# A change to a kernel

A Trainium2 kernel in raw Bass. Each change is traced through the code before it is run; then its result is given, and at the end why.

## The inputs

The reference program's inputs, by name, type and shape:

~~~text
x: float32 [4, 1024, 256]
ctx_768: float32 [4, 64, 192]
mask_BxS2_bk0: bool [4, 64]
L0_attn_W_charge: float32 [1, 256]
L0_attn_b_charge: float32 [1]
L0_attn_W_shell: float32 [64, 256]
L0_attn_b_shell: float32 [64]
L0_attn_omega: float32 [32, 64]
L0_attn_rff_bias: float32 [32]
L0_attn_W_combine: float32 [64, 320]
L0_attn_W_v: float32 [256, 256]
L0_attn_b_v: float32 [256]
L0_attn_W_out: float32 [256, 256]
L0_attn_b_out: float32 [256]
L0_attn_log_temp: float32 []
L0_xattn_W_q: float32 [256, 512]
L0_xattn_W_k: float32 [192, 512]
L0_xattn_W_v: float32 [192, 512]
L0_xattn_W_o: float32 [512, 256]
L0_xattn_b_o: float32 [256]
L0_ffn_Wr: float32 [256, 8]
L0_ffn_br: float32 [8]
L0_ffn_W1: float32 [8, 256, 1024]
L0_ffn_b1: float32 [8, 1024]
L0_ffn_W2: float32 [8, 1024, 256]
L0_ffn_b2: float32 [8, 256]
L1_attn_w_q: float32 [16, 64, 256]
L1_attn_w_k: float32 [16, 64, 256]
L1_attn_w_v: float32 [16, 64, 256]
L1_attn_w_o: float32 [256, 1024]
L1_xattn_Wq: float32 [256, 256]
L1_xattn_bq: float32 [256]
L1_xattn_Wkv: float32 [512, 192]
L1_xattn_bkv: float32 [512]
L1_xattn_Wo: float32 [256, 256]
L1_xattn_bo: float32 [256]
L1_ffn_w_gate: float32 [1024, 256]
L1_ffn_w_up: float32 [1024, 256]
L1_ffn_w_down: float32 [256, 1024]
~~~

## The kernel

This version passes the check below. Parts that the changes do not touch are left out, as marked.

~~~python
from contextlib import ExitStack
import math
import concourse.bass as bass
from concourse import mybir
P = 128
B, T, D = 4, 1024, 256
NT = T // P
DC = D // P
HALF = 512
CTX, CK = 192, 64
SHELL, RFF, ORDERS, COMB = 64, 32, 5, 64
FF = 1024
FC = FF // P
EXPERTS = 8
XH0, XD0 = 8, 64
XH1, XD1 = 16, 16
# ... lines 17 to 22 stand in the diff
TWO_PI_HI = 6.28125
TWO_PI_LO = 2.0 * math.pi - 6.28125
PI_BELOW = 3.1415925
EPS = 1e-5
F32 = mybir.dt.float32
F32R = mybir.dt.float32r
BF16 = mybir.dt.bfloat16
F16 = mybir.dt.float16
# ... lines 31 to 38 left out
def decoder_kernel(nc, a, out):
    ctx = ExitStack()
    with ctx:
        def sb(name, shape, dt=F32, stack=ctx):
            return stack.enter_context(nc.sbuf_tensor(name, shape, dt))
        def sem(name):
            return ctx.enter_context(nc.semaphore(name))
# ... lines 46 to 48 left out
        xTh = sb("xTh", [P, DC, T], F32R)
        xTl = sb("xTl", [P, DC, T], F32R)
        idf = sb("idf", [P, P])
# ... lines 52 to 88 left out
        br = sb("br", [1, EXPERTS])
# ... lines 90 to 96 left out
        nv = sb("nv", [P, NT])
        nt1 = sb("nt1", [P, NT])
        ctxT = sb("ctxT", [P, 2, CK])
        mrow4 = sb("mrow4", [1, CK // 4], I32)
        mrow = sb("mrow", [1, XH0 * CK], BF16)
        sums = sb("sums", [P, 4])
# ... lines 103 to 108 stand in the diff
                made = {n: phase.enter_context(nc.sbuf_tensor(n, s, d)) for n, s, d in names_shapes}
            return made
        S = arena([
            ("s_wsh", [P, DC, 66], F32), ("s_om", [SHELL, P], F32), ("s_wc", [SHELL, ORDERS, COMB], F32),
            ("s_wv", [P, DC, D], F32), ("s_wo", [P, DC, D], F32), ("s_bv", [P, DC], F32), ("s_bo", [P, D], F32),
            ("s_bvb", [P, DC, P], F32), ("s_lt", [P, 1], F32), ("s_t", [P, 4], F32),
            ("s_iota", [P, T], I32), ("s_dist", [P, T], F32),
            ("s_g", [P, 2048], F32), ("s_u", [P, 2048], F32), ("s_d", [P, 2048], F32),
            ("s_q", [P, 2048], F32), ("s_abs", [P, 4], F32), ("s_i8", [P, 8], F32)])
        A = arena([
            ("a_sh", [P, NT, 66], F32), ("a_sq", [P, NT, SHELL], F32), ("a_ss", [P, NT], F32),
            ("a_rn", [P, NT], F32), ("a_shn", [P, NT, P], F32),
            ("a_shTh", [SHELL, T], F32R), ("a_shTl", [SHELL, T], F32R),
            ("a_p", [SHELL, T], F32), ("a_k", [SHELL, T], F32), ("a_r", [SHELL, T], F32), ("a_phs", [SHELL, T], F32),
            ("a_phh", [SHELL, T], F32R), ("a_phl", [SHELL, T], F32R),
            ("a_y", [P, NT, ORDERS * COMB], F32), ("a_acc", [P, NT, COMB], F32), ("a_phi", [P, NT, P], F32),
            ("a_q", [P, NT], F32), ("a_v", [P, NT, D], F32),
            ("a_qs", [P, T], F32R), ("a_k1", [P, T], F32R), ("a_k2", [P, T], F32R),
            ("a_sm", [P, 2, T], F32), ("a_pe", [P, 2, T], F32), ("a_pt", [P, 2, T], F32)])
        X = arena([
            ("c_kT", [P, 4, CK], F32), ("c_vT", [P, 4, CK], F32),
            ("c_kB", [P, 4, P], F32), ("c_vB", [P, 4, P], F32), ("c_kC", [P, 2, HALF], F32), ("c_vC", [P, 2, HALF], F32),
# ... lines 131 to 136 left out
        M = arena([
# ... lines 138 to 141 left out
            ("m_h", [P, 2, HALF], F32),
            ("m_hh", [P, FC, HALF], F32R), ("m_hl", [P, FC, HALF], F32R)])
        L = arena([
            ("l_w", [P, 3, DC, P], F32), ("l_wh", [P, 3, DC, P], F32R), ("l_wl", [P, 3, DC, P], F32R),
            ("l_q0", [P, T], F32R), ("l_q1", [P, T], F32R),
# ... lines 147 to 153 stand in the diff
            ("g_t", [P, NT, D], F32), ("g_xq", [P, NT, D], BF16), ("g_xT", [P, DC, T], BF16),
            ("g_g", [P, 2, FF], F32), ("g_h", [P, 2, FF], F32), ("g_r", [P, 2, FF], F32), ("g_hq", [P, 2, FF], BF16),
            ("g_hT", [P, 2, FF], BF16), ("g_hm", [P, NT], F32), ("g_hs", [P, NT], F32), ("g_hi", [P, NT], F32)])
        s_w = sem("s_w")
        s_wq = sem("s_wq")
        s_qa = sem("s_qa")
        s_qs = sem("s_qs")
        s_gc = sem("s_gc")
        s_sa = sem("s_sa")
        s_sv = sem("s_sv")
        s_sp = sem("s_sp")
        s_xin = sem("s_xin")
        s_ctx = sem("s_ctx")
        s_xu = sem("s_xu")
        s_xb = sem("s_xb")
        s_out = sem("s_out")
        s_used = sem("s_used")
        s_xn = sem("s_xn")
        s_tr = sem("s_tr")
        s_hi = sem("s_hi")
        s_lo = sem("s_lo")
# ... lines 175 to 178 left out
        def f32(ap):
            return ap.bitcast(F32)
# ... lines 181 to 197 left out
        def ln_step(v, b, n, src, k):
# ... lines 199 to 203 left out
            else:
                v.wait_ge(s_xu, b * (NPH * NT) + (n - 1) * NT + k + 1)
# ... lines 206 to 209 left out
            lo = min(group)
# ... lines 211 to 216 left out
            for t in group:
                v.tensor_scalar(xn[:, t, :], src[:, t, :], ag[:, t, 0:1], rsd[:, t:t + 1],
                                ALU.subtract, ALU.mult).then_inc(s_xn, 1)
# ... lines 220 to 223 left out
        def ln_pe(pe, b, n, groups=range(NG)):
            for g in groups:
                pe.wait_ge(s_xn, b * (NPH * NT) + n * NT + 2 * g + 2)
# ... lines 227 to 235 left out
        def ln_group(n, g):
            bank = ps[:, 6 + g % 2, :].rearrange("p (c t) -> p c t", c=DC)
            first = min(ln_order(n)[2 * g:2 * g + 2])
# ... lines 239 to 269 left out
        def att_pe(pe, at, bl, base, q, k1, k2, val, hooks={}):
# ... lines 271 to 303 left out
            def pv(k):
# ... lines 305 to 326 left out
        def att_a(s, at, bl, base, src, hooks={}):
            n_bl = len(bl)
            def exp(k):
# ... lines 330 to 335 left out
                ins = s.activation(at.pe_[:, k % 2, 0:n], src(k)[:, 0:n], ACT.Exp, bias=nmax[:, k % 2:k % 2 + 1],
                                   accum_out=sums[:, k % 2:k % 2 + 1])
# ... lines 338 to 442 left out
                last.then_inc(a_sem["pt"], 1)
            pe.wait_ge(a_sem["qs"], b * 2 + 2)
# ... lines 445 to 449 left out
        def a_a(s, b):
# ... lines 451 to 467 left out
            for t in range(NT):
                s.wait_ge(a_sem["y"], b * NT + t + 1)
                s.copy(A["a_y"][:, t, :], ps[:, Y_BANKS[t % 4], 0:ORDERS * COMB]).then_inc(a_sem["ya"], 1)
            for g in range(2):
                cols = slice(g * HALF, (g + 1) * HALF)
                s.wait_ge(a_sem["pt"], b * 2 + g + 1)
                s.copy(A["a_k1"][:, cols], ps[:, 4 + g, :]).then_inc(a_sem["k1"], 1)
            s.wait_ge(a_sem["k1"], b * 2 + 2)
            s.copy(A["a_qs"][0:64, :], f32(A["a_k1"][0:64, :])).then_inc(a_sem["qs"], 1)
# ... lines 477 to 479 left out
        def a_v(v, b):
# ... lines 481 to 495 left out
            for g in range(2):
                cols = slice(g * HALF, (g + 1) * HALF)
                v.wait_ge(a_sem["sth"], b * 2 + g + 1)
                v.tensor_tensor(A["a_shTl"][:, cols], ps[0:SHELL, 4 + g, :], f32(A["a_shTh"][:, cols]),
                                ALU.subtract).then_inc(a_sem["stl"], 1)
# ... lines 501 to 515 left out
            for g in range(2):
                cols = slice(g * HALF, (g + 1) * HALF)
                v.wait_ge(a_sem["phh"], b * 2 + g + 1)
                v.tensor_tensor(A["a_phl"][:, cols], A["a_phs"][:, cols], f32(A["a_phh"][:, cols]), ALU.subtract).then_inc(a_sem["ph"], 1)
# ... lines 520 to 530 left out
            for g in range(2):
                cols = slice(g * HALF, (g + 1) * HALF)
                v.wait_ge(a_sem["k1"], b * 2 + g + 1)
                v.tensor_tensor(A["a_k2"][:, cols], ps[:, 4 + g, :], f32(A["a_k1"][:, cols]), ALU.subtract)
            v.drain()
            v.tensor_copy(A["a_qs"][64:128, :], f32(A["a_k2"][64:128, :])).then_inc(a_sem["qs"], 1)
# ... lines 537 to 540 left out
            def rows_scaled(k, i, n):
                v.tensor_tensor(A["a_sm"][:, k % 2, 0:n], banks_of(k)[:, 0:n], decay[:, T - n:T], ALU.mult).then_inc(AT0.s["soft"], 1)
                v.wait_ge(AT0.s["soft"], b * len(bl0) + k + 1)
                return A["a_sm"][:, k % 2, 0:n]
            def finish(k, h, i, o, r):
                v.scalar_tensor_tensor(out=x[:, i, :], in0=o, scalar=r, in1=x[:, i, :], op0=ALU.mult, op1=ALU.add).then_inc(s_xu, 1)
# ... lines 547 to 550 left out
        class Cross:
            def __init__(self, name, n, heads, hd, kv_bank, m_bank, u_bank):
                self.n, self.h, self.hd = n, heads, hd
                self.kv_bank, self.m_bank, self.u_bank = kv_bank, m_bank, u_bank
                self.hpc = P // hd
                self.nc_ = heads // self.hpc
                self.W = heads * CK
# ... lines 558 to 565 stand in the diff
            if cr is C0:
                return x0_wq, x0_wk, x0_wv, x0_wo, X["c_kB"], X["c_vB"], blk0
            return x1_wq, x1_wk, x1_wv, x1_wo, X["c_kC"], X["c_vC"], blk1
        def x_pe_kv(pe, cr, b):
            _, wk, wv, _, _, _, _ = cross_w(cr)
# ... lines 571 to 576 left out
            last.then_inc(cr.s["kv"], 1)
        def x_pe_m(pe, cr, b):
            wq, _, _, _, kB, _, _ = cross_w(cr)
            q = cr.s
            pe.wait_ge(q["bd"], b * 2 + 2)
            cw = cr.hpc * CK
            for dc in range(DC):
                for c in range(cr.nc_):
                    col = c * cw
                    o = ps[:, cr.m_bank + dc * cr.nb + col // HALF, col % HALF:col % HALF + cw]
                    last = pe.matmul(o, wq[:, c, dc * P:(dc + 1) * P], kB[:, c, 0:cw], start=True, stop=True)
            last.then_inc(q["m"], 1)
        def x_pe_bias(pe, cr, b):
            _, _, _, _, kB, _, _ = cross_w(cr)
            for c in range(2):
                last = pe.matmul(ps[:, c, :], x1_bqb[:, c, :], kB[:, c, :], start=True, stop=True)
            last.then_inc(cr.s["br"], 1)
        def x_pe_u(pe, cr, b):
            _, _, _, wo, _, vB, _ = cross_w(cr)
# ... lines 596 to 607 left out
        def x_a_m(s, cr, b):
# ... lines 609 to 611 left out
            s.activation(X["c_mh"][:, :, 0:cr.W], x_m_ps(cr), ACT.Copy, scale=sc).then_inc(q["mh"], 1)
            if cr is C1:
                s.wait_ge(q["br"], b + 1)
                s.activation(X["c_bh"][:], ps[:, 0:2, :].rearrange("p a w -> p (a w)"), ACT.Copy, scale=sc).then_inc(q["bh"], 1)
        def x_a_u(s, cr, b):
            s.wait_ge(cr.s["u"], b + 1)
            s.copy(x_u_sb(cr, "c_uh"), x_u_ps(cr)).then_inc(cr.s["uh"], 1)
        def x_kv_ps(cr, j):
            return ps[:, cr.kv_bank + j, 0:cr.nc_ * CK].rearrange("p (c k) -> p c k", k=CK)
        def x_diagonal(eng, cr, b):
            _, _, _, _, kB, vB, blk = cross_w(cr)
            for src, dst in ((X["c_kT"], kB), (X["c_vT"], vB)):
# ... lines 624 to 627 left out
                last.then_inc(cr.s["bd"], 1)
        def x_v_kv(v, cr, b):
            v.wait_ge(cr.s["kv"], b + 1)
# ... lines 631 to 635 left out
        def x_a_kv(s, cr, b):
            s.wait_ge(cr.s["kv"], b + 1)
            s.copy(X["c_kT"][:, 0:cr.nc_, :], x_kv_ps(cr, 0)).then_inc(cr.s["kvT"], 1)
            s.copy(X["c_vT"][:, 0:cr.nc_, :], x_kv_ps(cr, 1)).then_inc(cr.s["kvT"], 1)
        def x_v_m(v, cr, b):
            q = cr.s
            sc = float(cr.hd) ** -0.5
            v.wait_ge(q["mh"], b + 1)
# ... lines 644 to 646 left out
            last.then_inc(q["ml"], 1)
        def x_v_bias(v, cr, b):
            q = cr.s
            sc = float(cr.hd) ** -0.5
            if cr is C1:
                v.wait_ge(q["bh"], b + 1)
# ... lines 653 to 670 left out
        def x_pe(pe, cr, b):
# ... lines 672 to 695 left out
            def pv(t):
# ... lines 697 to 716 left out
        def x_a(s, cr, b):
            q = cr.s
            nb4 = cr.pairs // 4
            def exp(t):
# ... lines 721 to 786 left out
        m_sem = {k: sem(f"m_{k}") for k in
                 ("mean", "meanv", "sc", "idx", "w1a", "w1", "w2", "w1h", "w1l", "w2h", "w2l", "up", "h", "hh", "hl", "dn", "seen")}
        def m_pe(pe, b):
# ... lines 790 to 805 left out
            for hf in range(2):
                cols = slice(hf * HALF, (hf + 1) * HALF)
                for f in range(FC):
                    n = hf * FC + f
                    if n >= 4:
                        pe.wait_ge(m_sem["h"], b * 2 * FC + n - 3)
                    o = ps[:, n % 4, :]
                    fs = slice(f * P, (f + 1) * P)
                    if hf == 0 and f % (FC // 2) == 0:
                        pe.wait_ge(m_sem["w1l"], b * 2 + 2 * f // FC + 1)
                    for c in range(DC):
                        last = mm3(pe, o, M["m_w1h"][:, c, fs], M["m_w1l"][:, c, fs], xTh[:, c, cols], xTl[:, c, cols], c == 0, c == DC - 1)
                    last.then_inc(m_sem["up"], 1)
                if hf == 0:
                    pe.wait_ge(m_sem["w2l"], b + 1)
                pe.wait_ge(m_sem["hl"], b * 2 * FC + (hf + 1) * FC)
                for t in range(4):
                    n = hf * 4 + t
                    if n >= 2:
                        pe.wait_ge(s_xu, b * (NPH * NT) + 2 * NT + n - 1)
# ... lines 826 to 830 left out
                    last.then_inc(m_sem["dn"], 1)
        def m_a(s, b):
            ln_a(s, b, 2)
            for f in range(2):
                if f == 0:
                    s.wait_ge(m_sem["w1a"], b * 16 + 16)
                else:
                    s.wait_ge(m_sem["w1"], b * 48 + 48)
                s.copy(M["m_w1h"][:, :, f * HALF:(f + 1) * HALF], M["m_w1"][:, :, f * HALF:(f + 1) * HALF]).then_inc(m_sem["w1h"], 1)
            s.wait_ge(m_sem["w2"], b * 16 + 16)
            s.copy(M["m_w2h"][:], M["m_w2"][:]).then_inc(m_sem["w2h"], 1)
            for n in range(2 * FC):
                s.wait_ge(m_sem["up"], b * 2 * FC + n + 1)
                if n >= 2:
                    s.wait_ge(m_sem["hl"], b * 2 * FC + n - 1)
                s.activation(M["m_h"][:, n % 2, :], ps[:, n % 4, :], ACT.Relu, bias=M["m_b1"][:, n % FC:n % FC + 1]).then_inc(m_sem["h"], 1)
        def m_v(v, b):
            v.wait_ge(m_sem["mean"], b + 1)
            v.tensor_scalar(M["m_mean"][:], ps[:, 0:2, 0], 1.0 / T, None, ALU.mult).then_inc(m_sem["meanv"], 1)
            v.wait_ge(m_sem["sc"], b + 1)
# ... lines 851 to 854 left out
            v.max_index(M["m_idx"][:], M["m_top"][:], M["m_sc"][:]).then_inc(m_sem["idx"], 1)
            ln_lo(v, b, 2)
            for f in range(2):
                cols = slice(f * HALF, (f + 1) * HALF)
                v.wait_ge(m_sem["w1h"], b * 2 + f + 1)
                v.tensor_tensor(M["m_w1l"][:, :, cols], M["m_w1"][:, :, cols], f32(M["m_w1h"][:, :, cols]), ALU.subtract).then_inc(m_sem["w1l"], 1)
            v.wait_ge(m_sem["w2h"], b + 1)
            v.tensor_tensor(M["m_w2l"][:], M["m_w2"][:], f32(M["m_w2h"][:]), ALU.subtract).then_inc(m_sem["w2l"], 1)
            v.wait_ge(s_xb, b * 4 + 3)
            for n in range(2 * FC):
                v.wait_ge(m_sem["h"], b * 2 * FC + n + 1)
                if n == FC:
                    v.wait_ge(m_sem["dn"], b * NT + 4)
                v.tensor_copy(M["m_hh"][:, n % FC, :], M["m_h"][:, n % 2, :]).then_inc(m_sem["hh"], 1)
                v.wait_ge(m_sem["hh"], b * 2 * FC + n + 1)
                v.tensor_tensor(M["m_hl"][:, n % FC, :], M["m_h"][:, n % 2, :], f32(M["m_hh"][:, n % FC, :]), ALU.subtract).then_inc(m_sem["hl"], 1)
                if n % FC == FC - 1:
                    for t in range(4):
                        k = n // FC * 4 + t
                        v.wait_ge(m_sem["dn"], b * NT + k + 1)
                        v.tensor_tensor(x[:, k, :], x[:, k, :], ps[:, 4 + k % 2, 0:D], ALU.add).then_inc(s_xu, 1)
                        ln_step(v, b, 3, x, k)
        def m_g(g, b):
            g.wait_ge(s_xn, b * (NPH * NT) + 3 * NT)
            g.wait_ge(m_sem["w1"], b * 48 + 48)
            g.tensor_tensor(x[:], x[:], M["m_b2"][:].unsqueeze(1).to_broadcast([P, NT, D]), ALU.add).then_inc(s_xb, 1)
        def m_sp(sp, b):
            sp.wait_ge(m_sem["idx"], b + 1)
            sp.sem_inc(m_sem["seen"], 1)
            e = sp.value_load(M["m_idx"][0:1, 0:1], min_val=0, max_val=EXPERTS - 1)
            sp.dma_start(M["m_w1"][:, :, 0:HALF], a["m_w1"][bass.ds(e, 1), :, 0:HALF].rearrange("o (c p) f -> p (o c) f", p=P)).then_inc(m_sem["w1a"], 16)
            sp.dma_start(M["m_w1"][:, :, HALF:FF], a["m_w1"][bass.ds(e, 1), :, HALF:FF].rearrange("o (c p) f -> p (o c) f", p=P)).then_inc(m_sem["w1"], 16)
            sp.dma_start(M["m_b1"][:], a["m_b1"][bass.ds(e, 1)].rearrange("o p f -> p (o f)")).then_inc(m_sem["w1"], 16)
            sp.dma_start(M["m_b2"][:], a["m_b2"][bass.ds(e, 1)].to_broadcast([P, D])).then_inc(m_sem["w1"], 16)
            sp.dma_start(M["m_w2"][:], a["m_w2"][bass.ds(e, 1)].rearrange("o (c p) f -> p (o c) f", p=P)).then_inc(m_sem["w2"], 16)
        bl1 = [(h, i) for h in range(2) for i in range(NT - 1, -1, -1)]
        NB1 = len(bl1)
        l_sem = {k: sem(f"l_{k}") for k in (
            "w", "wh", "wl",
            "k", "ks", "kh", "kl", "dup0", "dup1",
# ... lines 895 to 918 stand in the diff
                           c == 0, c == DC - 1)
            last.then_inc(done, 1)
        def l_values(pe, g, bank):
            for t in range(4):
                tok = slice((4 * g + t) * P, (4 * g + t + 1) * P)
                for c in range(DC):
                    last = mm3(pe, ps[:, bank, t * P:(t + 1) * P], xTh[:, c, tok], xTl[:, c, tok], L["l_wh"][:, 2, c, :],
                               L["l_wl"][:, 2, c, :], c == 0, c == DC - 1)
            last.then_inc(q_["v"], 1)
        def l_turn_o(pe, g, bank):
            for t in range(4):
                last = pe.transpose(ps[:, bank, t * P:(t + 1) * P], L["l_o"][:, 4 * g + t, :], idf[:])
            last.then_inc(q_["ot"], 1)
        def l_out(pe, g, bank):
            for t in range(2):
                tok = slice((2 * g + t) * P, (2 * g + t + 1) * P)
                last = pe.matmul(ps[:, bank, t * D:(t + 1) * D], L["l_oT"][:, tok], L["l_wo"][:], start=True, stop=True)
            last.then_inc(q_["wo"], 1)
        def l_score(pe, it, k, first=False):
            h, i = bl1[k % NB1]
            n = (i + 1) * P
            pair = it + k // NB1
            if k % NB1 == 0 or k % NB1 == NT:
                pe.wait_ge(q_["ql"], pair * 2 + h + 1)
                pe.wait_ge(q_[f"dup{h}"], pair * 32 + 32)
            if not (first and k < 2):
                pe.wait_ge(q_["exp"], it * NB1 + k - 1)
            s = banks_of(k)
            for c0 in range(0, n, HALF):
                c1 = min(n, c0 + HALF)
                lhs = LQ[h][:, i * P:(i + 1) * P]
# ... lines 950 to 965 stand in the diff
                pe.wait_ge(q_["v3"], it * 2 + 1)
# ... lines 967 to 982 stand in the diff
            n = b * HP
            pe.wait_ge(s_lo, ln_done(b, 3))
            pe.wait_ge(q_["wl"], n + 2)
            for hf in range(2):
                l_proj(pe, 1, hf, 2 + hf, q_["k"])
            for hf in range(2):
# ... lines 989 to 1037 stand in the diff
                    if k > 11:
                        pe.wait_ge(q_["xo"], it * 4 - 3 + k - 11)
                    l_out(pe, k - 11, 6)
        def l_pe_end(pe, b):
            last_pair = b * HP + HP - 1
            pe.wait_ge(q_["o"], last_pair * 2 + 2)
# ... lines 1044 to 1047 left out
            pe.wait_ge(q_["oh"], last_pair * 2 + 2)
            for g in range(4):
                if g == 2:
                    x_pe_m(pe, C1, b)
                if g >= 2:
                    pe.wait_ge(s_xu, b * (NPH * NT) + 3 * NT + 2 * g - 2)
                l_out(pe, g, 7 - g % 2)
            x_pe_bias(pe, C1, b)
# ... lines 1056 to 1077 stand in the diff
        def l_key_upper(s, n, h):
            mine, _ = own(h)
            s.wait_ge(q_["ks"], n * 2 + 2)
            s.copy(LK1[h][mine, :], L["l_ks"][mine, :]).then_inc(q_["kh"], 1)
        def l_query_upper(s, n, h):
            mine, _ = own(h)
            s.wait_ge(q_["qs"], n * 2 + 2)
            s.copy(LQ[h][mine, :], L["l_qs"][mine, :]).then_inc(q_["qh"], 1)
        def l_value_upper(s, n, h):
            s.wait_ge(q_["vs"], n * 2 + 2)
            s.copy(L["l_v"][:, 0, :, h * SD:(h + 1) * SD], L["l_vs"][:, :, h * SD:(h + 1) * SD]).then_inc(q_["v1"], 1)
        def l_stage(s, n, m, hf, bank):
            made, staged = (("k", "ks"), ("q", "qs"), ("v", "vs"))[m]
            s.wait_ge(q_[made], n * 2 + hf + 1)
            if m == 0:
                s.copy(L["l_ks"][:, halves(hf)], ps[:, bank, :]).then_inc(q_[staged], 1)
            elif m == 1:
                s.activation(L["l_qs"][:, halves(hf)], ps[:, bank, :], ACT.Copy, scale=0.125).then_inc(q_[staged], 1)
            else:
                s.copy(L["l_vs"][:, 4 * hf:4 * hf + 4, :].rearrange("p t d -> p (t d)"), ps[:, bank, :]).then_inc(q_[staged], 1)
        def l_a_first(s, b):
            n = b * HP
            l_w_a(s, n)
            for m in range(2):
                for hf in range(2):
                    l_stage(s, n, m, hf, 2 + 2 * m + hf)
                if m == 0:
                    l_key_upper(s, n, 0)
                else:
                    l_query_upper(s, n, 0)
# ... lines 1108 to 1163 stand in the diff
                    s.dma_start(L["l_wo"][:], a["l_wo"][bass.ds(hp, 1)].rearrange("o p d -> p (o d)")).then_inc(q_["wod"], 16)
        def l_a_end(s, b):
            last_pair = b * HP + HP - 1
            for g in range(2):
                l_copy_o(s, last_pair, g, 7 - g)
        def l_max(v, it, k, first=False):
            _, i = bl1[k % NB1]
            v.wait_ge(q_["score"], it * NB1 + k + 1)
            if not (first and k < 2):
# ... lines 1173 to 1192 stand in the diff
        def l_w_v(v, n):
            v.wait_ge(q_["wh"], n + 1)
            v.tensor_tensor(L["l_wl"][:], L["l_w"][:], f32(L["l_wh"][:]), ALU.subtract).then_inc(q_["wl"], 1)
        def l_query_lower(v, n, h):
            mine, other = own(h)
            v.wait_ge(q_["qh"], n * 2 + h + 1)
            v.tensor_tensor(LQ[h][other, :], L["l_qs"][mine, :], f32(LQ[h][mine, :]), ALU.subtract).then_inc(q_["ql"], 1)
# ... lines 1200 to 1229 stand in the diff
            x_v_kv(v, C1, b)
            for t in range(NT):
                if t == NT // 2:
                    x_v_m(v, C1, b)
                v.wait_ge(q_["wo"], last_pair * 4 + t // 2 + 1)
                v.tensor_tensor(x[:, t, :], x[:, t, :], ps[:, 7 - (t // 2) % 2, (t % 2) * D:(t % 2 + 1) * D], ALU.add).then_inc(s_xu, 1)
                ln_step(v, b, 4, x, t)
            v.sem_inc(q_["xo"], 4)
        def l_key_lower(g, n, h):
            mine, _ = own(h)
            g.wait_ge(q_["kh"], n * 2 + h + 1)
            if h == 1:
                g.wait_ge(q_["v3"], n * 2 + 1)
            g.tensor_tensor(LK2[h][mine, :], L["l_ks"][mine, :], f32(LK1[h][mine, :]), ALU.subtract).then_inc(q_["kl"], 1)
        def l_value_lower(g, n, h):
            cols = slice(h * SD, (h + 1) * SD)
            g.wait_ge(q_["v1"], n * 2 + h + 1)
            if h == 1:
                g.wait_ge(q_["kl"], n * 2 + 2)
            g.tensor_tensor(L["l_vr"][:], L["l_vs"][:, :, cols], L["l_v"][:, 0, :, cols], ALU.subtract).then_inc(q_["vr"], 1)
            g.tensor_tensor(L["l_v"][:, 1, :, cols], L["l_vs"][:, :, cols], L["l_v"][:, 0, :, cols], ALU.subtract).then_inc(q_["v2"], 1)
            g.wait_ge(q_["vr"], n * 2 + h + 1)
            g.wait_ge(q_["v2"], n * 2 + h + 1)
            g.tensor_tensor(L["l_v"][:, 2, :, cols], L["l_vr"][:], L["l_v"][:, 1, :, cols], ALU.subtract).then_inc(q_["v3"], 1)
        def l_g_first(g, b):
            l_key_lower(g, b * HP, 0)
            l_value_lower(g, b * HP, 0)
            l_key_lower(g, b * HP, 1)
        def l_g_body(g, it, more):
            l_value_lower(g, it, 1)
            if more:
# ... lines 1261 to 1276 stand in the diff
        def g_pe(pe, b):
            def turn_x(g):
                pe.wait_ge(g_sem["xq"], b * 2 + g + 1)
                o = psb(6 + g)
                for c in range(DC):
                    for t in range(4):
                        last = pe.transpose(o[:, c * HALF + t * P:c * HALF + (t + 1) * P], G["g_xq"][:, 4 * g + t, c * P:(c + 1) * P], idb[:])
                last.then_inc(g_sem["tp"], 1)
            def updown(t):
                tok = slice(t * P, (t + 1) * P)
                for m, w in ((0, wg_q), (1, wu_q)):
                    if t >= 1:
                        pe.wait_ge(g_sem["si" if m == 0 else "gh"], b * NT + t)
                    for n in range(2):
                        for c in range(DC):
                            last = pe.matmul(ps[:, 2 * m + n, :], G["g_xT"][:, c, tok], w[:, c, n * HALF:(n + 1) * HALF],
# ... lines 1293 to 1301 left out
            def down(t):
                pe.wait_ge(g_sem["hT"], b * NT + t + 1)
                if t >= 2:
                    pe.wait_ge(s_xu, b * (NPH * NT) + 5 * NT + t - 1)
# ... lines 1306 to 1319 left out
        def g_v(v, b):
            for g in range(2):
# ... lines 1322 to 1334 left out
                v.tensor_scalar(G["g_xq"][:, four, :], G["g_t"][:, four, :], MAGIC, 127.0, ALU.subtract, ALU.min).then_inc(g_sem["xq"], 1)
            def hidden(t):
# ... lines 1337 to 1342 left out
                hm, hs, hi = G["g_hm"][:, t:t + 1], G["g_hs"][:, t:t + 1], G["g_hi"][:, t:t + 1]
# ... lines 1344 to 1348 left out
                v.reciprocal(hs, hm).then_inc(g_sem["hs"], 1)
                v.tensor_scalar(hi, hm, wsc[:, 2:3], None, ALU.mult)
            def add(t):
                v.wait_ge(g_sem["dn"], b * NT + t + 1)
                v.scalar_tensor_tensor(out=x[:, t, :], in0=ps[:, 6 + t % 2, 0:D], scalar=G["g_hi"][:, t:t + 1],
                                       in1=x[:, t, :], op0=ALU.mult, op1=ALU.add).then_inc(s_xu, 1)
            hidden(0)
            for t in range(NT):
# ... lines 1357 to 1361 left out
                v.tensor_scalar(G["g_hq"][:, t % 2, :], G["g_r"][:, t % 2, :], MAGIC, 127.0, ALU.subtract, ALU.min).then_inc(g_sem["hq"], 1)
# ... lines 1363 to 1367 left out
                s.wait_ge(g_sem["tp"], b * 2 + g + 1)
# ... lines 1369 to 1434 left out
        def setup_a(s):
# ... lines 1436 to 1446 left out
            s.copy(wsh_h[:], S["s_wsh"][:]).then_inc(s_sa, 1)
            s.copy(om_h[:], S["s_om"][:]).then_inc(s_sa, 1)
            s.wait_ge(s_sv, 2)
            s.copy(wc_h[:], S["s_wc"][:].rearrange("p m o -> p (m o)")).then_inc(s_sa, 1)
            s.copy(ones_r[:], ones_f[0:2, :]).then_inc(s_sa, 1)
            s.wait_ge(s_sp, 1)
            s.copy(wvo_h[:], ps[:, 0, :].rearrange("p (c d) -> p c d", c=DC)).then_inc(s_sa, 1)
# ... lines 1454 to 1512 left out
        def _(sp):
            for dst, src in quant_loads:
                sp.dma_start(dst, src).then_inc(s_wq, 16)
            for dst, src in loads:
                sp.dma_start(dst, src).then_inc(s_w, 16)
            sp.sem_inc(s_used, 1)
            sp.sem_inc(l_sem["wl"], 1)
            sp.sem_inc(l_sem["xo"], 1)
            with sp.Fori(0, B) as b:
                sp.wait_ge(s_used, b + 1)
                sp.dma_start(xin[:], a["x"][bass.ds(b, 1)].rearrange("o (t p) d -> p (o t) d", p=P)).then_inc(s_xin, 16)
                sp.dma_start(ctxT[:, 0, :], a["ctxT"][bass.ds(b, 1), 0:P].rearrange("o c k -> (o c) k")).then_inc(s_ctx, 16)
# ... lines 1525 to 1532 stand in the diff
            setup_g(g)
            g.wait_ge(s_sv, SV)
            g.sem_inc(s_out, 16)
            with g.Fori(0, B) as b:
                g.wait_ge(s_out, b * 16 + 16)
                g.wait_ge(s_xn, b * (NPH * NT) + NT)
                g.tensor_tensor(x[:], xin[:], bvo[:].unsqueeze(1).to_broadcast([P, NT, D]), ALU.add).then_inc(s_xb, 1)
                g.wait_ge(C0.s["kvT"], b * 2 + 2)
# ... lines 1541 to 1544 left out
                with g.Fori(0, HP - 1) as hp:
                    l_g_body(g, b * HP + hp, True)
                l_g_body(g, b * HP + HP - 1, False)
                x_g(g, C1, b, x1_bo)
        @block.scalar
        def _(s):
            setup_a(s)
            s.wait_ge(s_sv, SV)
            with s.Fori(0, B) as b:
# ... lines 1554 to 1570 left out
                s.wait_ge(s_xu, b * (NPH * NT) + NPH * NT)
                s.dma_start(out[bass.ds(b, 1)].rearrange("o (t p) d -> p (o t) d", p=P), x[:]).then_inc(s_out, 16)
        @block.vector
        def _(v):
# ... lines 1575 to 1595 left out
        def _(pe):
            setup_pe(pe)
            pe.wait_ge(s_sv, SV)
            with pe.Fori(0, B) as b:
                ln_pe(pe, b, 0)
                a_pe(pe, b)
                pe.wait_ge(s_xu, b * (NPH * NT) + 1 * NT)
# ... lines 1603 to 1612 left out
                pe.wait_ge(s_xu, b * (NPH * NT) + 4 * NT)
# ... lines 1614 to 1673 left out
~~~

## The check

Each version is built for the chip and then run in the instruction-level simulator with its race detector on. The run must end, and the outputs must be finite and agree with the reference within bounds. A version can fail by a data race, a semaphore race, a deadlock, NaN or inf, wrong values, a read of memory that it has not written, or a refusal by the build. The simulator fills memory that was never written with NaN and refuses most reads of bytes that still belong to an earlier tile.

## Change 1, to the kernel above

~~~diff
--- before.py
+++ after.py
@@ -17,6 +17,8 @@
 SD = 64
 HP = 8
 NPH = 6
+NS = 4
+AHEAD = 5
 NEG = -1.0e30
 MASKED = -float(2.0 ** 127)
 MAGIC = 12582912.0
@@ -103,6 +105,7 @@
         nmax = sb("nmax", [P, 4])
         rec = sb("rec", [P, 4])
         recs = sb("recs", [P, 2, NT])
+        lsum = sb("lsum", [P, 2, NT])
         ps = ctx.enter_context(nc.psum_tensor("ps", [P, 8, HALF], F32))
         def arena(names_shapes):
             with ExitStack() as phase:
@@ -147,7 +150,7 @@
             ("l_k10", [P, T], F32R), ("l_k11", [P, T], F32R), ("l_k20", [P, T], F32R), ("l_k21", [P, T], F32R),
             ("l_ks", [P, T], F32), ("l_qs", [P, T], F32), ("l_vs", [P, NT, P], F32),
             ("l_v", [P, 3, NT, P], BF16), ("l_vr", [P, NT, SD], F32),
-            ("l_pe", [P, 2, T], F32), ("l_pt", [P, 2, 2, T], F16), ("l_o", [P, NT, P], F32),
+            ("l_pe", [P, 2, T], F32), ("l_ph", [P, NS, 2 * T], F16), ("l_pt", [P, NS, 2 * NT, P], F16), ("l_o", [P, NT, P], F32),
             ("l_oT", [P, T], F32), ("l_wo", [P, D], F32)])
         G = arena([
             ("g_amx", [P, NT], F32), ("g_s", [P, NT], F32), ("g_inv", [P, NT], F32), ("g_ig", [P, NT], F32), ("g_iu", [P, NT], F32),
@@ -558,8 +561,10 @@
                 self.nb = self.W // HALF
                 self.pairs = heads // 2
                 self.s = {k: sem(f"{name}_{k}") for k in
-                          ("kv", "kvT", "bd", "m", "mh", "ml", "u", "uh", "ul", "br", "bh", "b2",
+                          ("kv", "kvT" if n == 1 else "br", "bd", "m", "mh", "ml", "u", "uh", "ul", "b2",
                            "sc", "mx", "sm", "ex", "su", "pn", "tp", "th", "tl", "pv")}
+                if n == 4:
+                    self.s["bh"] = sem(f"{name}_bh")
         C0 = Cross("x0", 1, XH0, XD0, 4, 6, 4)
         C1 = Cross("x1", 4, XH1, XD1, 0, 2, 2)
         def cross_w(cr):
@@ -895,24 +900,19 @@
             "q", "qs", "qh", "ql",
             "v", "vs", "v1", "vr", "v2", "v3",
             "score", "max", "exp", "rc",
-            "tp", "p1", "p2", "pv",
+            "hi", "lo", "pt0", "pt1", "pt2", "pt3", "pv",
             "o", "ot", "oh",
             "wod", "wo", "xo")}
         q_ = l_sem
         LQ = [L["l_q0"], L["l_q1"]]
         LK1 = [L["l_k10"], L["l_k11"]]
         LK2 = [L["l_k20"], L["l_k21"]]
-        def banks_in(i):
-            return i // 4 + 1
-        def parts(k):
-            return sum(banks_in(bl1[j % NB1][1]) for j in range(k))
-        NP1 = parts(NB1)
         def own(h):
             return (slice(0, 64), slice(64, 128)) if h == 0 else (slice(64, 128), slice(0, 64))
         def halves(hf):
             return slice(hf * HALF, (hf + 1) * HALF)
-        def part_cols(i, j):
-            return slice(j * HALF, min((j + 1) * HALF, (i + 1) * P))
+        def turned(it, k):
+            return q_[f"pt{k % NS}"], (it * (NB1 // NS) + k // NS + 1) * 16
         def l_proj(pe, m, hf, bank, done):
             for c in range(DC):
                 last = mm3(pe, ps[:, bank, :], L["l_wh"][:, m, c, :], L["l_wl"][:, m, c, :], xTh[:, c, halves(hf)], xTl[:, c, halves(hf)],
@@ -950,16 +950,6 @@
                 pe.matmul(s[:, c0:c1], lhs, LK1[h][:, c0:c1], start=True, stop=False)
                 pe.matmul(s[:, c0:c1], lhs, LK2[h][:, c0:c1], start=False, stop=c1 < n)
             pe.matmul(s[:, n - P:n], idb[:], causal[:], start=False, stop=True).then_inc(q_["score"], 1)
-        def l_turn(pe, it, k, first=False):
-            _, i = bl1[k % NB1]
-            pe.wait_ge(q_["exp"], it * NB1 + k + 1)
-            for j in range(i + 1):
-                if j % 4 == 0 and not (first and k == 0) and j // 4 < banks_in(bl1[(k - 1) % NB1][1]):
-                    pe.wait_ge(q_["p2"], it * NP1 + parts(k - 1) + j // 4 + 1)
-                o = ps[:, 4 + j // 4, (j % 4) * P:(j % 4 + 1) * P]
-                last = pe.transpose(o, L["l_pe"][:, k % 2, j * P:(j + 1) * P], idf[:])
-                if j == i or j % 4 == 3:
-                    last.then_inc(q_["tp"], 1)
         def l_pv(pe, it, k, first, more):
             h, i = bl1[k]
             if k == 0:
@@ -967,16 +957,14 @@
                 pe.wait_ge(q_["xo"], it * 4 - 3 if not first else it * 4 + 1)
             if k == NT:
                 pe.wait_ge(q_["v3"], it * 2 + 2)
-                if more:
-                    pe.wait_ge(q_["qs"], it * 2 + 4)
-                else:
+                if not first:
                     pe.wait_ge(q_["oh"], it * 2)
-            pe.wait_ge(q_["p2"], it * NP1 + parts(k + 1))
+            pe.wait_ge(*turned(it, k))
             o = ps[:, 6 + h, i * SD:(i + 1) * SD]
             products = [(0, 0), (0, 1), (0, 2), (1, 0), (1, 1)]
             for j in range(i + 1):
                 for n, (pp, vv) in enumerate(products):
-                    last = pe.matmul(o, L["l_pt"][:, k % 2, pp, j * P:(j + 1) * P], L["l_v"][:, vv, j, h * SD:(h + 1) * SD],
+                    last = pe.matmul(o, L["l_pt"][:, k % NS, pp * (i + 1) + j, :], L["l_v"][:, vv, j, h * SD:(h + 1) * SD],
                                      start=j == 0 and n == 0, stop=j == i and n == len(products) - 1)
             last.then_inc(q_["pv"], 1)
         def l_pe_first(pe, b):
@@ -989,49 +977,32 @@
                 l_proj(pe, 0, hf, 4 + hf, q_["q"])
             for g in range(2):
                 l_values(pe, g, 6 + g)
-            l_score(pe, n, 0, True)
-            l_score(pe, n, 1, True)
-            l_turn(pe, n, 0, True)
-            l_score(pe, n, 2, True)
+            for k in range(AHEAD):
+                l_score(pe, n, k, True)
         def l_pe_body(pe, it, first, more):
             for k in range(NB1):
-                if k + 1 < NB1 or more:
-                    l_turn(pe, it, k + 1)
+                if k + AHEAD < NB1 or more:
+                    l_score(pe, it, k + AHEAD)
                 l_pv(pe, it, k, first, more)
-                if k + 3 < NB1 or more:
-                    l_score(pe, it, k + 3)
+                if more and k in (0, 1):
+                    if k == 0:
+                        pe.wait_ge(q_["wl"], it + 3)
+                    l_proj(pe, 1, k, 4 + k, q_["k"])
                 if not first and k == 1:
                     pe.wait_ge(q_["o"], it * 2)
                     l_turn_o(pe, 0, 7)
                 if not first and k == 2:
                     pe.wait_ge(q_["oh"], it * 2 - 1)
                     l_turn_o(pe, 1, 7)
-                if more and k == 3:
-                    pe.wait_ge(q_["wl"], it + 3)
-                    if first:
-                        pe.wait_ge(q_["vs"], it * 2 + 2)
-                    else:
-                        pe.wait_ge(q_["oh"], it * 2)
-                    l_proj(pe, 1, 0, 7, q_["k"])
-                if more and k == 4:
-                    pe.wait_ge(q_["ks"], it * 2 + 3)
-                    l_proj(pe, 1, 1, 7, q_["k"])
-                if more and k == 5:
-                    pe.wait_ge(q_["ks"], it * 2 + 4)
-                    l_proj(pe, 0, 0, 7, q_["q"])
-                if more and k == 6:
-                    pe.wait_ge(q_["qs"], it * 2 + 3)
-                    l_proj(pe, 0, 1, 7, q_["q"])
+                if more and k in (3, 4):
+                    pe.wait_ge(q_["ks"], it * 2 + k)
+                    l_proj(pe, 0, k - 3, k + 1, q_["q"])
+                if more and k in (6, 7):
+                    pe.wait_ge(q_["qs"], it * 2 + k - 3)
+                    l_values(pe, k - 6, k - 2)
                 if k == 9:
                     pe.wait_ge(q_["o"], it * 2 + 1)
-                if more and k == 9:
-                    l_values(pe, 0, 6)
-                if more and k == 10:
-                    pe.wait_ge(q_["vs"], it * 2 + 3)
-                    l_values(pe, 1, 6)
                 if not first and k == 11:
-                    if more:
-                        pe.wait_ge(q_["vs"], it * 2 + 4)
                     pe.wait_ge(q_["oh"], it * 2)
                     pe.wait_ge(q_["wod"], it * 16)
                 if not first and 11 <= k < 15:
@@ -1056,22 +1027,22 @@
             pe.wait_ge(C1.s["ml"], b + 1)
             x_pe_u(pe, C1, b)
         def l_exp(s, it, k, first=False):
-            _, i = bl1[k % NB1]
+            h, i = bl1[k % NB1]
             n = (i + 1) * P
             s.wait_ge(q_["max"], it * NB1 + k + 1)
             if not (first and k < 2):
-                s.wait_ge(q_["tp"], it * NP1 + parts(k - 1))
-                s.wait_ge(q_["rc"], it * NB1 + k - 1)
+                s.wait_ge(q_["lo"], it * NB1 + k - 1)
+            if not (first and k < NB1) and i == NT - 1:
+                s.wait_ge(q_["rc"], (it + k // NB1) * 2 + h - 1)
             s.activation(L["l_pe"][:, k % 2, 0:n], banks_of(k)[:, 0:n], ACT.Exp, bias=nmax[:, k % 2:k % 2 + 1],
-                         accum_out=sums[:, k % 2:k % 2 + 1]).then_inc(q_["exp"], 1)
-        def l_upper(s, it, k, first):
-            _, i = bl1[k]
-            if not (first and k < 2):
-                s.wait_ge(q_["pv"], it * NB1 + k - 1)
-            for j in range(banks_in(i)):
-                here = part_cols(i, j)
-                s.wait_ge(q_["tp"], it * NP1 + parts(k) + j + 1)
-                s.copy(L["l_pt"][:, k % 2, 0, here], ps[:, 4 + j, 0:here.stop - here.start]).then_inc(q_["p1"], 1)
+                         accum_out=lsum[:, h, i:i + 1]).then_inc(q_["exp"], 1)
+        def l_upper(s, it, k, first=False):
+            _, i = bl1[k % NB1]
+            n = (i + 1) * P
+            s.wait_ge(q_["exp"], it * NB1 + k + 1)
+            if not (first and k < NS):
+                s.wait_ge(*turned(it, k - NS))
+            s.copy(L["l_ph"][:, k % NS, 0:n], L["l_pe"][:, k % 2, 0:n]).then_inc(q_["hi"], 1)
         def l_w_a(s, n):
             s.wait_ge(q_["w"], n * 16 + 16)
             s.copy(L["l_wh"][:], L["l_w"][:]).then_inc(q_["wh"], 1)
@@ -1108,56 +1079,62 @@
             for hf in range(2):
                 l_stage(s, n, 2, hf, 6 + hf)
             l_value_upper(s, n, 0)
-            l_exp(s, n, 0, True)
             l_key_upper(s, n, 1)
             l_query_upper(s, n, 1)
+            l_exp(s, n, 0, True)
+            l_exp(s, n, 1, True)
+            l_upper(s, n, 0, True)
+            l_exp(s, n, 2, True)
+            l_upper(s, n, 1, True)
+            l_exp(s, n, 3, True)
+            l_upper(s, n, 2, True)
         def l_copy_o(s, pair, g, bank):
             s.wait_ge(q_["ot"], pair * 2 + g + 1)
             s.copy(L["l_oT"][:, halves(g)], ps[:, bank, :]).then_inc(q_["oh"], 1)
         def l_a_body(s, it, hp, first, more):
             for k in range(NB1):
-                l_upper(s, it, k, first)
-                if k + 1 < NB1 or more:
-                    l_exp(s, it, k + 1, first)
+                if k + 4 < NB1 or more:
+                    l_exp(s, it, k + 4, first)
+                if k + 3 < NB1 or more:
+                    l_upper(s, it, k + 3, first)
                 if k == 0:
                     if not first:
                         s.wait_ge(q_["pv"], it * NB1)
                     l_value_upper(s, it, 1)
-                if not first and k == 2:
-                    s.wait_ge(q_["ot"], it * 2 - 1)
-                    s.wait_ge(q_["xo"], it * 4 - 3)
-                    s.copy(L["l_oT"][:, halves(0)], ps[:, 7, :]).then_inc(q_["oh"], 1)
-                if not first and k == 3:
-                    s.wait_ge(q_["ot"], it * 2)
-                    s.copy(L["l_oT"][:, halves(1)], ps[:, 7, :]).then_inc(q_["oh"], 1)
-                if more and k == 1:
+                if more and k == 0:
                     s.wait_ge(q_["v"], it * 2 + 2)
                     l_w_a(s, it + 1)
+                if not first and k == 2:
+                    s.wait_ge(q_["xo"], it * 4 - 3)
+                    l_copy_o(s, it - 1, 0, 7)
+                if not first and k == 3:
+                    l_copy_o(s, it - 1, 1, 7)
+                if more and k == 2:
+                    s.wait_ge(q_["kl"], it * 2 + 2)
+                    l_stage(s, it + 1, 0, 0, 4)
+                if more and k == 3:
+                    l_stage(s, it + 1, 0, 1, 5)
                 if more and k == 4:
-                    s.wait_ge(q_["kl"], it * 2 + 2)
-                    l_stage(s, it + 1, 0, 0, 7)
-                if more and k == 5:
-                    l_stage(s, it + 1, 0, 1, 7)
-                if more and k == 6:
                     s.wait_ge(q_["score"], it * NB1 + NT)
                     l_key_upper(s, it + 1, 0)
                     s.wait_ge(q_["ql"], it * 2 + 2)
-                    l_stage(s, it + 1, 1, 0, 7)
+                    l_stage(s, it + 1, 1, 0, 4)
+                if more and k == 5:
+                    l_stage(s, it + 1, 1, 1, 5)
+                if more and k == 6:
+                    l_query_upper(s, it + 1, 0)
                 if more and k == 7:
-                    l_stage(s, it + 1, 1, 1, 7)
+                    s.wait_ge(q_["v3"], it * 2 + 2)
+                    l_stage(s, it + 1, 2, 0, 4)
                 if more and k == 8:
-                    l_query_upper(s, it + 1, 0)
-                if more and k == 10:
-                    s.wait_ge(q_["v3"], it * 2 + 2)
-                    l_stage(s, it + 1, 2, 0, 6)
-                if more and k == 11:
-                    l_stage(s, it + 1, 2, 1, 6)
+                    l_stage(s, it + 1, 2, 1, 5)
+                if more and k == 9:
                     s.wait_ge(q_["pv"], it * NB1 + NT)
                     l_value_upper(s, it + 1, 0)
-                if more and k == 13:
+                if more and k == 12:
                     s.wait_ge(q_["score"], it * NB1 + NB1)
                     l_key_upper(s, it + 1, 1)
-                if more and k == 14:
+                if more and k == 13:
                     l_query_upper(s, it + 1, 1)
                 if k == 15:
                     s.wait_ge(q_["xo"], it * 4 + 1)
@@ -1173,20 +1150,15 @@
                 v.wait_ge(q_["exp"], it * NB1 + k - 1)
             v.tensor_reduce(nmax[:, k % 2:k % 2 + 1], banks_of(k)[:, 0:(i + 1) * P], AX.X, ALU.max, negate=True).then_inc(q_["max"], 1)
         def l_lower(v, it, k):
-            _, i = bl1[k]
-            for j in range(banks_in(i)):
-                here = part_cols(i, j)
-                v.wait_ge(q_["p1"], it * NP1 + parts(k) + j + 1)
-                v.tensor_tensor(L["l_pt"][:, k % 2, 1, here], ps[:, 4 + j, 0:here.stop - here.start],
-                                L["l_pt"][:, k % 2, 0, here], ALU.subtract).then_inc(q_["p2"], 1)
-        def l_inverse(v, it, k, first):
-            h, i = bl1[k]
-            v.wait_ge(q_["exp"], it * NB1 + k + 1)
-            if k % NT == 0 and not first:
-                v.wait_ge(q_["o"], it * 2 - 1 + h)
-            v.reciprocal(recs[:, h, i:i + 1], sums[:, k % 2:k % 2 + 1]).then_inc(q_["rc"], 1)
+            _, i = bl1[k % NB1]
+            n = (i + 1) * P
+            v.wait_ge(q_["hi"], it * NB1 + k + 1)
+            v.tensor_tensor(L["l_ph"][:, k % NS, n:2 * n], L["l_pe"][:, k % 2, 0:n], L["l_ph"][:, k % NS, 0:n],
+                            ALU.subtract).then_inc(q_["lo"], 1)
         def l_finish(v, pair, h):
-            v.wait_ge(q_["rc"], pair * NB1 + (h + 1) * NT)
+            v.wait_ge(q_["exp"], pair * NB1 + (h + 1) * NT)
+            v.reciprocal(recs[:, h, :], lsum[:, h, :]).then_inc(q_["rc"], 1)
+            v.wait_ge(q_["rc"], pair * 2 + h + 1)
             v.wait_ge(q_["pv"], pair * NB1 + (h + 1) * NT)
             v.tensor_tensor(L["l_o"][:, :, h * SD:(h + 1) * SD], ps[:, 6 + h, :].rearrange("p (i d) -> p i d", d=SD),
                             recs[:, h, :].unsqueeze(2).to_broadcast([P, NT, SD]), ALU.mult).then_inc(q_["o"], 1)
@@ -1200,30 +1172,33 @@
         def l_v_first(v, b):
             n = b * HP
             l_w_v(v, n)
-            l_query_lower(v, n, 0)
-            l_max(v, n, 0, True)
-            l_max(v, n, 1, True)
+            for h in range(2):
+                l_query_lower(v, n, h)
+            for k in range(AHEAD):
+                l_max(v, n, k, True)
+                if k >= 2:
+                    l_lower(v, n, k - 2)
         def l_v_body(v, it, first, more):
             for k in range(NB1):
-                l_lower(v, it, k)
-                l_inverse(v, it, k, first)
-                if k + 2 < NB1 or more:
-                    l_max(v, it, k + 2)
+                if k + AHEAD < NB1 or more:
+                    l_max(v, it, k + AHEAD)
+                if k + 3 < NB1 or more:
+                    l_lower(v, it, k + 3)
                 if not first and k == 0:
                     l_finish(v, it - 1, 1)
                 if more and k == 1:
                     l_w_v(v, it + 1)
+                if more and k == 7:
+                    l_query_lower(v, it + 1, 0)
                 if k == 8:
                     l_finish(v, it, 0)
-                if more and k == 9:
-                    l_query_lower(v, it + 1, 0)
+                if more and k == 14:
+                    l_query_lower(v, it + 1, 1)
                 if not first and k >= 12:
                     g = k - 12
                     v.wait_ge(q_["wo"], it * 4 - 3 + g)
                     v.tensor_tensor(x[:, 2 * g:2 * g + 2, :].rearrange("p t d -> p (t d)"), x[:, 2 * g:2 * g + 2, :].rearrange("p t d -> p (t d)"),
                                     ps[:, 6, :], ALU.add).then_inc(q_["xo"], 1)
-                if k == 2:
-                    l_query_lower(v, it, 1)
         def l_v_end(v, b):
             last_pair = b * HP + HP - 1
             l_finish(v, last_pair, 1)
@@ -1261,16 +1236,39 @@
                 l_key_lower(g, it + 1, 0)
                 l_value_lower(g, it + 1, 0)
                 l_key_lower(g, it + 1, 1)
-        def l_sp_body(sp, b, hp):
-            it = b * HP + hp
-            sp.wait_ge(s_xu, b * (NPH * NT) + 3 * NT)
+        def l_load_w(sp, it, hp):
             sp.wait_ge(q_["wl"], it + 1)
             sp.dma_start(L["l_w"][:], a["l_w"][bass.ds(hp, 1)].rearrange("o p m c e -> p (o m) c e")).then_inc(q_["w"], 16)
+        def l_dup(sp, it, h):
+            mine, other = own(h)
+            sp.wait_ge(q_["kl"], it * 2 + h + 1)
+            sp.dma_start(f32(LK1[h][other, :]), f32(LK1[h][mine, :])).then_inc(q_[f"dup{h}"], 16)
+            sp.dma_start(f32(LK2[h][other, :]), f32(LK2[h][mine, :])).then_inc(q_[f"dup{h}"], 16)
+        def l_flip(sp, it, k, first=False):
+            _, i = bl1[k % NB1]
+            n = (i + 1) * P
+            sp.wait_ge(q_["lo"], it * NB1 + k + 1)
+            if not (first and k < NS):
+                sp.wait_ge(q_["pv"], it * NB1 + k - NS + 1)
+            sp.dma_start_transpose(L["l_pt"][:, k % NS, 0:2 * (i + 1), :], L["l_ph"][:, k % NS, 0:2 * n]).then_inc(q_[f"pt{k % NS}"], 16)
+        def l_sp_first(sp, b):
+            n = b * HP
+            sp.wait_ge(s_xu, b * (NPH * NT) + 3 * NT)
+            l_load_w(sp, n, 0)
             for h in range(2):
-                mine, other = own(h)
-                sp.wait_ge(q_["kl"], it * 2 + h + 1)
-                sp.dma_start(f32(LK1[h][other, :]), f32(LK1[h][mine, :])).then_inc(q_[f"dup{h}"], 16)
-                sp.dma_start(f32(LK2[h][other, :]), f32(LK2[h][mine, :])).then_inc(q_[f"dup{h}"], 16)
+                l_dup(sp, n, h)
+            for k in range(3):
+                l_flip(sp, n, k, True)
+        def l_sp_body(sp, it, hp, first, more):
+            for k in range(NB1):
+                if more and k == 0:
+                    l_load_w(sp, it + 1, hp + 1)
+                if k + 3 < NB1 or more:
+                    l_flip(sp, it, k + 3, first)
+                if more and k == 7:
+                    l_dup(sp, it + 1, 0)
+                if more and k == 14:
+                    l_dup(sp, it + 1, 1)
         g_sem = {k: sem(f"g_{k}") for k in ("xq", "tp", "xT", "gt", "up", "si", "gh", "hq", "ht", "hT", "dn", "hs", "gr")}
         def psb(bank):
             return ps[:, bank, :].bitcast(BF16)
@@ -1525,8 +1523,11 @@
                 sp.dma_start(ctxT[0:64, 1, :], a["ctxT"][bass.ds(b, 1), P:CTX].rearrange("o c k -> (o c) k")).then_inc(s_ctx, 16)
                 sp.dma_start(mrow4[:], a["mask"][bass.ds(b, 1)]).then_inc(s_ctx, 16)
                 m_sp(sp, b)
-                with sp.Fori(0, HP) as hp:
-                    l_sp_body(sp, b, hp)
+                l_sp_first(sp, b)
+                l_sp_body(sp, b * HP, 0, True, True)
+                with sp.Fori(1, HP - 1) as hp:
+                    l_sp_body(sp, b * HP + hp, hp, False, True)
+                l_sp_body(sp, b * HP + HP - 1, HP - 1, False, False)
             sp.wait_ge(s_out, 16 * B + 16)
         @block.gpsimd
         def _(g):
~~~

### Trace

1. Hunks in diff order.
- Constants NS = 4 and AHEAD = 5.
- New `lsum` [P,2,NT] F32.
- Arena L: `l_pt` reshaped to [P,NS,2*NT,P] F16, new `l_ph` [P,NS,2*T] F16.
- Cross semaphores: `kvT` for n == 1, `br` for the other, `bh` only for n == 4.
- l_sem: `tp`, `p1`, `p2` removed; `hi`, `lo`, `pt0`..`pt3` added. `banks_in`, `parts` and `part_cols` go, `turned` arrives.
- `l_turn` (PE transposes into banks 4 and 5) removed. `l_pv` waits on `turned`.
- `l_pe_first` and `l_pe_body`: scores run 5 ahead, projections move to k = 0,1,3,4,6,7 on banks 4 and 5.
- `l_exp` and `l_upper`: new waits, row sum into `lsum`, fp16 copy into `l_ph`.
- `l_a_first` and `l_a_body`: exp 4 ahead, upper 3 ahead, stages moved.
- `l_lower` and `l_finish`, `l_v_first` and `l_v_body`: max 5 ahead, lower 3 ahead, `l_w_v` still at k == 1.
- SP: `l_load_w`, `l_dup`, `l_flip` (DMA transpose), and a peeled loop over hp.

2. Semaphore count. l_sem loses 3 names and gains 6. Each Cross had 20 names. C0 now has 10 + 8 = 18 and C1 has 19, so 3 are saved and the net change is 0. C0 keeps `kvT`, which `x_a_kv` raises and GpSimd waits on. C1 keeps `br` and `bh`, used by `x_pe_bias` and `x_a_m`. Whether `x_v_kv` names `kvT` lies in lines left out.

3. Legality of the transpose. Source `l_ph[:, slot, 0:2n]` is fp16 in SBUF, and the destination [P, 2(i+1), P] is fp16 in SBUF. It is issued from SP, which is HWDGE, with 128 partitions. The Trainium skill (DMA page, X-bar constraints) asks for a 2-byte dtype, an SBUF destination and an HWDGE issuer. All are met, and only SP issues transposes in the printed code. Block pp*(i+1)+j matches the layout upper 0:n, lower n:2n.

4. Does `l_ph` get overwritten while a flip reads it? `l_upper(k)` waits on `turned(it, k - NS)`. For it=0, k=4 this is pt0 >= 16, the completion of flip 0. With k = 16 in body 0, k - NS = 12 gives pt0 >= (0+3+1)*16 = 64, the fourth flip on slot 0. Each slot has its own semaphore, so increments do not mix. `l_pt` reuse: flip k waits on pv >= k-3, so product k-4 is done. Both hold.

5. `l_pe` slots: exp k waits on lo >= k-1, so lower k-2 has read `l_pe[k%2]`; lo follows hi, so upper k-2 is done also. `nmax`: max k waits on exp >= k-1, so exp k-2 is done. `lsum[:,h,i]`: exp at i == 7 waits on rc >= pair*2+h-1, which is the reciprocal of the same h one pair before. Nothing is open here.

6. Startup order, n = 0. PE scores 0..4; score 4 needs exp >= 3. ScalarE runs exp0, exp1, upper0, exp2, upper1, exp3, upper2. exp2 needs lo >= 1, which VectorE gives after max2. exp3 needs max >= 4 and lo >= 2, that is max3 and then lower1. max4 needs score >= 5 and exp >= 3. All of these proceed. After this prologue score = 5 and max = 5.

7. Banks 4 and 5 in the first body. They held the Q projection, read by `l_stage` m == 1. Score 0 waits on ql, behind qh, which waits on qs >= 2. The K projection at k = 0 therefore comes after the read. In a later pair the last occupant is V, staged to vs; `l_pv` k == 0 waits on v3, behind vs. Ordered.

8. Does the K projection at k = 0 get its weights? PE body k = 0, it = 0: `l_score(pe, it, 5)`, `l_pv(0)`, then `pe.wait_ge(q_["wl"], it + 3)`, i.e. wl >= 3. Sources of wl: `sp.sem_inc(l_sem["wl"], 1)` once, and `l_w_v(v, n)` once per pair. After `l_v_first` with n = 0, wl = 2. The third increment is `l_w_v(v, 1)`, at VectorE body k == 1.

9. What stands before that `l_w_v` on VectorE? Body k = 0: l_max(5), l_lower(3); finish is skipped for first. Body k = 1: `l_max(v, it, k + AHEAD)` = l_max(6), then l_lower(4), then l_w_v(1). l_max(6) opens with `v.wait_ge(q_["score"], it * NB1 + k + 1)` = score >= 7.

10. Who gives the seventh score? The prologue gives 5 and body k = 0 gives the sixth (index 5). Index 6 is `l_score(pe, it, 1 + 5)` at PE body k = 1, which stands after the wl wait of k = 0. So PE waits for wl = 3 from VectorE, and VectorE waits for score = 7 from PE.

11. Can another route open the cycle? No other printed line raises `wl` or `score`. The Trainium skill (PSUM page, and the TensorE page on its queue) states VectorE's queue is strict FIFO and that TensorE pulls only LDWEIGHTS ahead while matmuls stay in program order. Neither side can pass its wait. In the earlier code the PE wait stood at k == 3, by which time PE had issued scores up to index 5, while VectorE needed only index 3 before `l_w_v`.

12. Are the earlier stages reached? PE k = 0 pv(0) needs flip 0 (lo >= 1), v3 >= 1 and xo >= 1; the last is SP's initial increment, and the others come from the prologue. ScalarE k = 0: exp4 needs max 5 and lo >= 3; upper3; value_upper(1); v >= 2 is already given; l_w_a(1) needs w >= 32. SP loads that after wl >= 2. So wh = 2 arrives, but VectorE never reaches the line that uses it.

13. Remaining places, briefly. Output at k = 1, 2 uses bank 7 while head 0 products use bank 6; product 8 waits on oh. `l_out` uses bank 6 after o >= it*2+1. Arena L grows by 24 KiB, to roughly 100 KiB, close to what A already takes; the full total cannot be formed from the printed lines.

14. Weighing: the cycle of steps 8 to 10 is certain on every schedule and is met in the first pair of the first batch. No race was found before it. The forecast is that the run stops with PE at wl >= 3 and VectorE at score >= 7.

Verdict before the run: it deadlocks (chance of passing: 3 in 100).

### Result

The version deadlocked.

~~~text
DeadlockException: Deadlock detected!
simulate(): machine quiescent with 20 timeline(s) still parked — deadlock:
  Core 0: DVE waits for PE, PE waits for DVE.
  The program has branches, so an instruction said to be still to come may never run.
  Core 0: DVE is stuck at I-2889 (EventSemaphore, just before kernel.py:1151): l_score (Sem226) is 6 and must be >= 7. PE I-5104 (Matmult,
~~~

## Trying a fix

Steps 8 to 10 found this fault. The DVE line is `l_max` for index 6 in body k = 1: `score` is 6 and must be at least 7. The PE part is cut after its Matmult name; by the trace it is held at `wl` >= 3, which `l_w_v` would raise.

~~~diff
--- before.py
+++ after.py
@@ -1187,5 +1187,5 @@
                 if not first and k == 0:
                     l_finish(v, it - 1, 1)
-                if more and k == 1:
+                if more and k == 0:
                     l_w_v(v, it + 1)
                 if more and k == 7:
~~~

At k = 0 VectorE needs only six scores, and PE issues the sixth before its `wl` wait. `wh` comes from ScalarE body k = 0, whose waits on `v`, `w` and the previous products need nothing behind PE's wait. The `v` wait still protects `l_wl`. No semaphore or space is added. The later waits trace through without a cycle; the remaining risk is a hidden race or an arena overlap in left-out lines. Chance of passing: 85 in 100.

The patched version passed the check.

The run confirms that the check ends cleanly with `l_w_v` at k == 0; it was not run on a chip. The patch cures the fault and keeps the whole change. `l_max` 6 and `l_lower` 4 now stand behind the `wh` wait. The `wl` wait of `l_pe_body`, with the K projection that it guards, could instead move behind `l_score` 6, which was not run. The forecast's left-out lines remain unread, though the check met no fault in them.

## Why change 1 failed

The rule is in the code: an engine that has issued n scores may not wait for work queued behind the use of score n + 1. In change 1 `l_w_v` stands behind `l_max` 6, which needs a seventh score, and PE issues only six before its wait. The patch puts it behind `l_max` 5, the last item that those six can feed. Before the change, `l_score(pe, it, k + 3)` at k == 3 stood ahead of the `wl` wait, and VectorE needed only index 3.

A chip would hang too: the Trainium skill's PSUM page gives VectorE a strict FIFO and keeps matmuls in program order.

The trace in hindsight. The forecast before the run was right. Steps 8 to 10 decided it. Two steps hold false statements. Step 2 miscounts the Cross names: each had 22, not 20, and C0 now has 20 and C1 21, not 18 and 19; the 3 saved and the net change of 0 are right. Step 11 says "PE had issued scores up to index 5" by the old k == 3 wait, but index 6 was already issued there, so the old order was safe by a wider margin. Step 2 left the use of `kvT` in `x_v_kv` to left-out lines; no build refusal appeared. The deadlocked run did not test steps 4, 5, 7 and 13 beyond the first pair's opening. The patched version ran through every pair, and the check found no race there.

To carry over. When a change alters how far an engine runs ahead, or moves a cross-engine wait or the work that answers it, count for the first trip and for a later one how many items the waiting engine has issued at that wait. Compare this with the item the other engine must consume before it raises the awaited semaphore.
